# A change to a kernel

A Trainium2 kernel in Tile for eight cores. Each change is traced through the code before it is run; then its result is given, and at the end why.

## The inputs

From the reference program:

~~~python
kernel_name = 'mk_adj_ffn_d2_adj_r2_3270ae'
~~~

The reference program's inputs, by name, type and shape, before any split over the cores:

~~~text
x: bfloat16 [2048, 128]
adj: bfloat16 [2048, 2048]
L0_gnn_W_proj: bfloat16 [128, 128]
L0_gnn_b_proj: bfloat16 [128]
L0_gnn_W_gcn: bfloat16 [128, 128]
L0_gnn_b_gcn: bfloat16 [128]
L0_ffn_Wg: bfloat16 [128, 8]
L0_ffn_bg: bfloat16 [8]
L0_ffn_bias: bfloat16 [8]
L0_ffn_W1: bfloat16 [8, 128, 256]
L0_ffn_b1: bfloat16 [8, 256]
L0_ffn_W2: bfloat16 [8, 256, 128]
L0_ffn_b2: bfloat16 [8, 128]
L1_gnn_w: bfloat16 [128, 128]
L1_ffn_ln1_w: bfloat16 [128]
L1_ffn_ln2_w: bfloat16 [128]
L1_ffn_wq: bfloat16 [128, 128]
L1_ffn_wk: bfloat16 [64, 128]
L1_ffn_wv: bfloat16 [64, 128]
L1_ffn_wo: bfloat16 [128, 128]
L1_ffn_router_w: bfloat16 [8, 128]
L1_ffn_w1: bfloat16 [8, 341, 128]
L1_ffn_w2: bfloat16 [8, 128, 341]
L1_ffn_w3: bfloat16 [8, 341, 128]
~~~

## The kernel

This version passes the check below. Parts that the changes do not touch are left out, as marked.

~~~python
import numpy as np
import ml_dtypes
import concourse.bass as bass
from concourse import mybir
BF = mybir.dt.bfloat16
F32 = mybir.dt.float32
FR = mybir.dt.float32r
F16 = mybir.dt.float16
ALU = mybir.AluOpType
ACTF = mybir.ActivationFunctionType
GROUPS = [list(range(8))]
HIDB = [(0, 128), (128, 128), (256, 85)]
# ... lines 13 to 19 left out
def _tables():
    inv = 1.0 / 10000.0 ** (np.arange(0, 32, 2, dtype=np.float32) / 32)
    fr = np.outer(np.arange(2048, dtype=np.float32), inv)
    emb = np.concatenate([fr, fr], axis=-1)
# ... lines 24 to 42 left out
    for g in range(2):
        pk[g * 32:g * 32 + 32, g * 32:g * 32 + 32] = np.eye(32)
        pk[g * 32:g * 32 + 32, 64 + g * 32:64 + g * 32 + 32] = rot.T
    sel = np.zeros((128, 2, 2, 2, 96), np.float32)
    for g in range(2):
        for rep in range(2):
            c0 = rep * 64 + g * 32
            for d in range(32):
                sel[c0 + d, g, rep, 0, d] = 1.0
                sel[c0 + d, g, rep, 0, 64 + d] = 1.0
                sel[c0 + d, g, rep, 1, 32 + d] = 1.0
    cb = np.concatenate([ident, pq, pk, sel.reshape(128, 768)], axis=1).astype(ml_dtypes.bfloat16)
    mask = np.zeros((8, 128, 64), np.float32)
    for r in range(8):
# ... lines 57 to 63 stand in the diff
            pos[r, :, t] = 8 * (128 * t + np.arange(128)) + r
    key = np.concatenate([np.arange(8), 8 * np.arange(16), 128 * np.arange(16)]).astype(np.float32)
    return np.concatenate([rope, mask, pos, np.broadcast_to(key, (8, 128, 40))], axis=2), cb
def kernel(tc, ins, outs):
    nc = tc.nc
    out = outs[0]
    pid = nc.sync.partition_id()
    rope_np, cb_np = _tables()
    rope_d = nc.inline_tensor(rope_np, name="rope_tab")
    cb_d = nc.inline_tensor(cb_np, name="cb_tab")
    import contextlib
    st = contextlib.ExitStack()
    with st:
        ET = mybir.EngineType
        st.enter_context(tc.manual_schedule(engines={ET.PE, ET.Activation, ET.DVE, ET.Pool}))
        P = st.enter_context(tc.sbuf_pool(name="sb", bufs=1))
        SM = st.enter_context(tc.sbuf_pool(name="smalls", bufs=1))
        psum = {}
        early = contextlib.ExitStack()
        E = early.enter_context(tc.sbuf_pool(name="early", bufs=1))
        st.callback(lambda: wst.close())
        def phase(**tags):
            if psum:
                psum["st"].close()
            psum["st"] = contextlib.ExitStack()
            psum["n"] = psum.get("n", 0) + 1
            psum["pool"] = psum["st"].enter_context(tc.psum_pool(name=f"ps{psum['n']}", bufs=1))
            psum["tags"] = tags
            if "wbank" in tags:
                psum["wb"] = psum["pool"].tile([128, 512], F32, name="wbank")
        def bank(tag, dt=F32):
            cols, bufs = psum["tags"][tag]
# ... lines 96 to 104 stand in the diff
        nc.scalar.preload_act_table_set("exp_and_others")
        nc.scalar.dma_start(out=ident_t[:], in_=cb_d[:, 0:128])
        ident = ident_t[:]
        wproj = P.tile([128, 128], BF, name="wproj")
        nc.scalar.dma_start(out=wproj[:], in_=ins["L0_gnn_W_proj"][:, :])
        bproj = P.tile([128, 128], BF, name="bproj")
        nc.scalar.dma_start(out=bproj[:], in_=ins["L0_gnn_b_proj"][:].partition_broadcast(128))
        xo = P.tile([128, 2, 128], BF, name="xo")
        nc.sync.dma_start(
            out=xo[:],
            in_=ins["x"].rearrange("(t p r) d -> r p t d", t=2, p=128)[bass.ds(pid, 1)].rearrange("o p t d -> (o p) t d"),
        )
        arow = E.tile([128, 2, 2048], BF, name="arow")
        adjv = ins["adj"].rearrange("(t p r) j -> r t p j", t=2, p=128)
# ... lines 119 to 124 left out
        for i, k in enumerate(("L1_ffn_w1", "L1_ffn_w3")):
            src = ins[k][0]
# ... lines 127 to 129 left out
        wgb = P.tile([128, 8], BF, name="wgb")
        W1 = E.tile([128, 8, 256], BF, name="W1")
        W2 = E.tile([128, 8, 2, 128], BF, name="W2")
        cb = P.tile([128, 1152], BF, name="cb")
        bgpad = P.tile([128, 128], BF, name="bgpad")
        b2pad = P.tile([128, 1024], BF, name="b2pad")
        ones = P.tile([128, 128], BF, name="ones")
        mhalf = P.tile([128, 2], F32, name="mhalf")
        eps5 = P.tile([128, 4], F32, name="eps5")
        nc.vector.memset(ones[:], 1.0)
# ... lines 140 to 143 left out
        nc.vector.memset(bgpad[:], 0.0)
        nc.vector.memset(b2pad[:], 0.0)
        nc.sync.dma_start(out=gb16[:, 0], in_=ins["L0_gnn_W_gcn"][:, :])
        nc.sync.dma_start(out=bgpad[0:1, :], in_=ins["L0_gnn_b_gcn"][None, :])
        ln2 = P.tile([128, 1], BF, name="ln2")
        nc.sync.dma_start(out=ln2[:], in_=ins["L1_ffn_ln2_w"][:, None])
        nc.sync.dma_start(out=w2n[:], in_=ins["L1_ffn_w2"][0])
        nc.sync.dma_start(out=wgb[:], in_=ins["L0_ffn_Wg"][:, :])
        bg = P.tile([128, 2, 8], BF, name="bg")
        nc.sync.dma_start(out=bg[:, 0], in_=ins["L0_ffn_bg"][:].partition_broadcast(128))
        nc.sync.dma_start(out=bg[:, 1], in_=ins["L0_ffn_bias"][:].partition_broadcast(128))
        b1r = P.tile([8, 256], BF, name="b1r")
        nc.sync.dma_start(out=b1r[:], in_=ins["L0_ffn_b1"][:, :])
        nc.sync.dma_start(out=b2pad[0:1, :], in_=ins["L0_ffn_b2"].rearrange("e d -> (e d)")[None, :])
        nc.sync.dma_start(out=gb16[:, 1], in_=ins["L1_gnn_w"][:, :])
        nc.sync.dma_start(out=cb[:], in_=cb_d[:, 128:1280])
        ln1 = P.tile([128, 1], BF, name="ln1")
        nc.sync.dma_start(out=ln1[:], in_=ins["L1_ffn_ln1_w"][:, None])
        wqn = P.tile([128, 128], BF, name="wqn")
        nc.sync.dma_start(out=wqn[:], in_=ins["L1_ffn_wq"][:, :])
        wkn = P.tile([64, 128], BF, name="wkn")
        nc.sync.dma_start(out=wkn[:], in_=ins["L1_ffn_wk"][:, :])
        wvn = P.tile([64, 128], BF, name="wvn")
        nc.sync.dma_start(out=wvn[:], in_=ins["L1_ffn_wv"][:, :])
        won = P.tile([128, 128], BF, name="won")
        nc.sync.dma_start(out=won[:], in_=ins["L1_ffn_wo"][:, :])
        rwn = P.tile([8, 128], BF, name="rwn")
        nc.sync.dma_start(out=rwn[:], in_=ins["L1_ffn_router_w"][:, :])
        rope = P.tile([128, 618], F32, name="rope")
        nc.sync.dma_start(out=rope[:], in_=rope_d[bass.ds(pid, 1)].rearrange("o p c -> (o p) c"))
        msk = rope[:, 512:576]
        vbuf = P.tile([128, 16, 128], FR, name="vbuf")
        wexp = P.tile([128, 1152], BF, name="wexp")
        wg = P.tile([128, 8], FR, name="wg")
        gw = P.tile([128, 2, 128], F32, name="gw")
        wgcn, wl1 = gw[:, 0], gw[:, 1]
        def rstd(src, eps, name, r=None):
            v = SM.tile([128, 2], F32, name=name + "v")
            r = r or SM.tile([128, 2], F32, name=name + "r")
            bias = {1e-5: eps5[:, 0:1], 1e-6: eps5[:, 1:2], 0.0: 0.0}[eps]
            nc.scalar.activation(v[:], src, ACTF.Ln, bias=bias)
            nc.scalar.activation(r[:], v[:], ACTF.Exp, scale=-0.5)
            return r
        def stats(x, name, mv=None):
            s6 = SM.tile([128, 2, 6], F32, name=name + "s6")
            mv = mv or SM.tile([128, 2, 2], F32, name=name + "mv")
            for t in range(2):
                nc.vector.bn_stats(s6[:, t], x[:, t])
                nc.vector.bn_aggr(mv[:, t], s6[:, t])
            return mv
        def normed(x, mv, scale, name, dt=F32):
            y = P.tile([128, 2, 128], dt, name=name)
            for t in range(2):
                nc.vector.tensor_scalar(y[:, t], x[:, t], mv[:, t, 0:1], scale[:, t:t + 1], ALU.subtract, ALU.mult)
            return y
        def flip(y, name, dts):
            ps = small()
            for t in range(2):
                nc.tensor.transpose(ps[:, t * 128:t * 128 + 128], y[:, t], identf[:])
            rs = []
            for i, dt in enumerate(dts):
                r = P.tile([128, 256], dt, name=name + str(i))
                if i:
                    nc.vector.tensor_copy(r[:], ps[:, 0:256])
                else:
                    nc.scalar.copy(r[:], ps[:, 0:256])
                rs.append(r)
            return rs
        def gather(dst, src, pattern="R p f -> S p R f"):
            with tc.collective(replica_groups=GROUPS, shared_outs=[dst], sems=1) as cc:
                (recv,) = cc.sems
                inc = cc.remote_dma_broadcast_einops(dst, src, remote_sem=recv, repeat=pattern)
                cc.wait_inc(recv, inc, acquire=[dst])
# ... lines 217 to 219 left out
        identf = P.tile([128, 128], F32, name="identf")
        nc.vector.tensor_copy(identf[:], ident)
        mv0 = stats(xo, "ln0")
        v0 = SM.tile([128, 2], F32, name="v0")
        nc.vector.tensor_scalar(v0[:], mv0[:, :, 1], 1e-5, None, ALU.add)
        r0 = SM.tile([128, 2], F32, name="r0")
        nc.gpsimd.tensor_tensor(r0[:], v0[:], mhalf[:], ALU.pow)
        nmean = SM.tile([128, 2], F32, name="nmean")
        nc.vector.tensor_scalar(nmean[:], mv0[:, :, 0], -1.0, None, ALU.mult)
        pw = small()
        nc.tensor.matmul(pw[:, 0:128], ones[:], wproj[:], start=True, stop=True)
        wsum = P.tile([128, 128], F32, name="wsum")
        nc.scalar.copy(wsum[:], pw[:, 0:128])
        px = small(BF)
        for t in range(2):
            nc.tensor.transpose(px[:, t * 128:t * 128 + 128], xo[:, t], ident)
        xT = P.tile([128, 256], BF, name="xT")
        nc.vector.tensor_copy(xT[:], px[:, 0:256])
        ps = small()
        hp = P.tile([128, 2, 128], F32, name="hp")
        for t in range(2):
            nc.tensor.matmul(ps[:, t * 128:t * 128 + 128], xT[:, t * 128:t * 128 + 128], wproj[:], start=True, stop=True)
        for t in range(2):
            nc.vector.scalar_tensor_tensor(hp[:, t], wsum[:], nmean[:, t:t + 1], ps[:, t * 128:t * 128 + 128], ALU.mult, ALU.add)
        for t in range(2):
            nc.vector.scalar_tensor_tensor(hp[:, t], hp[:, t], r0[:, t:t + 1], bproj[:], ALU.mult, ALU.add)
        h2 = P.tile([128, 256], FR, name="h2")
        nc.scalar.activation(h2[:], hp[:].rearrange("p t d -> p (t d)"), ACTF.Tanh)
        h2all = E.tile([128, 8, 256], FR, name="h2all")
        gather(h2all[:], h2[:])
# ... lines 250 to 258 stand in the diff
        vs = []
        for c in range(4):
            half = c // 2
            v = bank("chunk", BF)[:].rearrange("p (r i) -> p r i", r=4)
            for k in range(4):
                for t in range(2):
# ... lines 265 to 278 stand in the diff
        fl0 = SM.tile([1, 1], mybir.dt.int32, name="fl0")
        for t in range(2):
            dump = E.tile([128, 2048], BF, name="dump", bufs=1)
            nc.vector.tensor_scalar(dump[:], arow[:, t], 0.0, 0.0, ALU.is_gt, ALU.add, accum_out=cnt[:, t:t + 1])
        nc.vector.tensor_scalar(badf[:], cnt[:], 350.5, None, ALU.is_gt)
        nc.vector.tensor_max(bad0[:], badf[:, 0:1], badf[:, 1:2])
        def top350():
            kf = E.tile([128, 2048], F32, name="kf")
            mk_ = E.tile([128, 2048], BF, name="mk")
            am = E.tile([128, 2, 2048], BF, name="am")
            th = E.tile([128, 4], F32, name="th")
            for t in range(2):
                dump = E.tile([128, 2048], BF, name="dump", bufs=1)
                nc.vector.tensor_scalar(kf[:], arow[:, t].bitcast(mybir.dt.int16), 0.0, 16437.0, ALU.max, ALU.min)
                nc.vector.memset(th[:, 0:1], 0.0)
                for bit in range(14, -1, -1):
                    nc.vector.tensor_scalar(th[:, 1:2], th[:, 0:1], float(1 << bit), None, ALU.add)
                    nc.vector.tensor_scalar(dump[:], kf[:], th[:, 1:2], 0.0, ALU.is_ge, ALU.add, accum_out=th[:, 2:3])
                    nc.vector.tensor_scalar(th[:, 2:3], th[:, 2:3], 349.5, float(1 << bit), ALU.is_gt, ALU.mult)
                    nc.vector.tensor_add(th[:, 0:1], th[:, 0:1], th[:, 2:3])
                nc.vector.tensor_scalar(dump[:], kf[:], th[:, 0:1], 0.0, ALU.is_gt, ALU.add, accum_out=th[:, 2:3])
                nc.vector.tensor_scalar(th[:, 3:4], th[:, 2:3], -1.0, 350.0, ALU.mult, ALU.add)
                nc.vector.tensor_scalar(mk_[:], kf[:], th[:, 0:1], None, ALU.is_equal)
                nc.vector.memset(am[:, t], 1.0)
                nc.vector.tensor_tensor_scan(kf[:], am[:, t], mk_[:], 0.0, ALU.mult, ALU.add)
                nc.vector.scalar_tensor_tensor(mk_[:], kf[:], th[:, 3:4], mk_[:], ALU.is_le, ALU.mult)
                nc.vector.tensor_add(mk_[:], mk_[:], dump[:])
                nc.vector.tensor_mul(am[:, t], arow[:, t], mk_[:])
            for c in range(4):
                v = bank("chunk", BF)[:].rearrange("p (r i) -> p r i", r=4)
                for k in range(4):
                    for t in range(2):
                        src = am[:, t, c // 2 * 1024:c // 2 * 1024 + 1024].rearrange("p (m r) -> p r m", r=8)[:, c % 2 * 4 + k]
# ... lines 312 to 325 stand in the diff
        lnf = P.tile([128, 2], F32, name="lnf")
        nc.vector.tensor_copy(lnf[:, 1:2], ln2[:])
        ln2 = lnf[:, 1:2]
        pw = small(BF)
        for i in range(2):
            for b, (h0, hn) in enumerate(HIDB):
                nc.tensor.transpose(pw[:, i * 342 + h0:i * 342 + h0 + hn], w13[0:hn, i, b], ident[0:hn, 0:hn])
        pw2 = small(BF)
        for b, (h0, hn) in enumerate(HIDB):
            nc.tensor.transpose(pw2[0:hn, b * 128:b * 128 + 128], w2n[:, h0:h0 + hn], ident)
        for i in range(2):
            nc.scalar.activation(wexp[:, i * 384:i * 384 + 341], pw[:, i * 342:i * 342 + 341], ACTF.Copy, scale=ln2)
        nc.scalar.copy(wexp[:, 768:1024], pw2[:, 0:256])
        nc.scalar.copy(wexp[0:85, 1024:1152], pw2[0:85, 256:384])
        wall = P.tile([128, 8, 1152], BF, name="wall")
        gather(wall[:], wexp[:])
        nc.gpsimd.tensor_copy(wl1, gb16[:, 1])
        nc.gpsimd.memset(vbuf[:, :, 64:128].bitcast(F32), 1.0)
        x1 = P.tile([128, 2, 128], F32, name="x1")
        pagg = {}
# ... lines 346 to 383 stand in the diff
            rep = SM.tile([128, 2, 8], F32, name=name + "rep")
            ex = SM.tile([128, 2, 8], F32, name=name + "ex")
            c = SM.tile([128, 2, 8], F32, name=name + "c")
            z = SM.tile([128, 2, 2], F32, name=name + "z")
            for t in range(2):
                nc.vector.max(m8[:, t], lg[:, t])
            nc.vector.tensor_sub(d[:], lg[:], m8[:, :, 0:1].broadcast_to((128, 2, 8)))
            if eps:
                nc.scalar.activation(ex[:], d[:], ACTF.Tanh, scale=0.5)
            else:
                nc.scalar.activation(ex[:], d[:], ACTF.Exp)
            during()
            nc.vector.memset(m8[:, :, 2:8], 3.0e38)
            for t in range(2):
                nc.vector.match_replace(rep[:, t], m8[:, t], lg[:, t], -3.0e38)
            nc.vector.tensor_tensor(rep[:], rep[:], lg[:], ALU.not_equal)
            mid()
            if eps:
                nc.vector.tensor_scalar(d[:], ex[:], -1.0, 1.0, ALU.mult, ALU.add)
                nc.vector.reciprocal(d[:], d[:])
                nc.vector.scalar_tensor_tensor(ex[:], ex[:], 1.0, d[:], ALU.add, ALU.mult)
                nc.vector.reduce_sum(z[:, :, 1], ex[:], axis=mybir.AxisListType.X)
            nc.vector.tensor_mul(c[:], rep[:], ex[:])
            nc.vector.reduce_sum(z[:, :, 0], c[:], axis=mybir.AxisListType.X)
            if eps:
                nc.vector.scalar_tensor_tensor(z[:, :, 0], z[:, :, 1], eps, z[:, :, 0], ALU.mult, ALU.add)
            rz = SM.tile([128, 2, 1], F32, name=name + "rz")
            nc.vector.reciprocal(rz[:, :, 0], z[:, :, 0])
            nc.vector.tensor_mul(c[:], c[:], rz[:].broadcast_to((128, 2, 8)))
            return c
        phase(small=(512, 3), py=(512, 4), wbank=(512, 1))
        pw = small()
        for b in range(2):
            nc.tensor.matmul(pw[:, b * 8:b * 8 + 8], b1r[:].rearrange("e (p b) -> e b p", b=2)[:, b], ident[0:8, 0:8], start=True, stop=True)
        b1T = P.tile([128, 2, 8], F32, name="b1T")
# ... lines 419 to 425 stand in the diff
        hTs = {}
        def up0(e):
            ph = small()
            for b in range(2):
                nc.tensor.matmul(ph[:, b * 256:b * 256 + 256], W1[:, e].rearrange("p (q b) -> p b q", b=2)[:, b], xh1T[:], start=True, stop=True)
            hT = E.tile([128, 2, 256], F16, name="hT", bufs=3)
            for b in range(2):
                nc.scalar.activation(hT[:, b], ph[:, b * 256:b * 256 + 256], ACTF.Relu, bias=b1T[:, b, e:e + 1])
            hTs[e] = hT
        pys = {}
        def down0(e):
            py = bank("py")
            pys[e] = py
            for t in range(2):
                nc.tensor.matmul(py[:, t * 128:t * 128 + 128], ones[:], b2pad[:, e * 128:e * 128 + 128], start=True, stop=False)
                for b in range(2):
                    nc.tensor.matmul(py[:, t * 128:t * 128 + 128], hTs[e][:, b, t * 128:t * 128 + 128], W2[:, e, b],
                                     start=False, stop=b == 1)
        up0(0)
        ps = small()
        for t in range(2):
            nc.tensor.matmul(ps[:, t * 8:t * 8 + 8], xh1r[:, t * 128:t * 128 + 128], wg[:], start=True, stop=True)
        lg = SM.tile([128, 2, 8], F32, name="lg0")
        for t in range(2):
            nc.vector.tensor_add(lg[:, t], ps[:, t * 8:t * 8 + 8], bgs[:])
        up0(1)
        c0 = top2(lg, "g0", 0.0)
        acc = x1
        for e in range(8):
# ... lines 455 to 458 left out
            nacc = E.tile([128, 2, 128], F32, name="acc0", bufs=2) if e < 7 else P.tile([128, 2, 128], F32, name="x2")
            for t in range(2):
                nc.vector.scalar_tensor_tensor(nacc[:, t], py[:, t * 128:t * 128 + 128], c0[:, t, e:e + 1], acc[:, t],
                                               ALU.mult, ALU.add)
# ... lines 463 to 466 left out
        phase(small=(512, 5), wbank=(512, 1))
        early.close()
        wst = contextlib.ExitStack()
        W = wst.enter_context(tc.sbuf_pool(name="wk", bufs=2))
        warm(3)
        di = rstd(deg[:], 0.0, "di")
        dg1 = SM.tile([128, 2], F32, name="dg1")
        mv2 = stats(x2, "ln2")
        r2 = rstd(mv2[:, :, 1], 1e-5, "ln2")
# ... lines 476 to 478 left out
        nc.scalar.copy(zt[:, 0], zf[:])
# ... lines 480 to 482 left out
        nc.vector.tensor_copy(lnf[:, 0:1], ln1[:])
        ln1 = lnf[:, 0:1]
# ... lines 485 to 489 left out
        woT = P.tile([64, 2, 128], FR, name="woT")
        rwT = P.tile([128, 8], F32, name="rwT")
        pw = small()
        nc.tensor.matmul(pw[:, 0:256], wqn[:], cb[:, 0:256], start=True, stop=True)
        nc.scalar.activation(wqT[:], pw[:, 0:256], ACTF.Copy, scale=ln1)
        pw = small()
        nc.tensor.matmul(pw[:, 0:128], wkn[:], cb[0:64, 256:384], start=True, stop=True)
        nc.tensor.matmul(pw[:, 128:192], wvn[:], ident[0:64, 0:64], start=True, stop=True)
        nc.scalar.activation(wkvT[:], pw[:, 0:192], ACTF.Copy, scale=ln1)
        pw = small()
# ... lines 500 to 502 left out
        nc.scalar.copy(woT[:].rearrange("p e o -> p (e o)"), pw[0:64, 0:256])
        nc.scalar.activation(rwT[:], pw[:, 256:264], ACTF.Copy, scale=ln2)
        warm(7)
        x2m = P.tile([128, 2, 128], F32, name="x2m")
        nc.gpsimd.tensor_scalar(x2m[:], x2[:], -1.0, None, ALU.add)
        ps = small()
        for k in range(16):
            half, r8 = k // 8, k % 8
            for l in range(2):
                nc.tensor.matmul(ps[:, 0:256], zall[:, r8, l, half * 128:half * 128 + 128], AT[k // 4][:, k % 4],
                                 start=k + l == 0, stop=k == 15 and l == 1)
                if k == 0 and l == 0:
                    for ll in range(2):
                        for t in range(2):
                            nc.tensor.matmul(ps[:, t * 128:t * 128 + 128], zt[:, ll, t], ident, start=False, stop=False,
                                             skip_group_check=True)
        hgT = P.tile([128, 256], F32, name="hgT")
        nc.scalar.copy(hgT[:, 0:128], ps[:, 0:128])
        nc.vector.tensor_copy(hgT[:, 128:256], ps[:, 128:256])
        ps = small()
# ... lines 523 to 525 left out
        for t in range(2):
            o = ps[:, t * 128:t * 128 + 128]
            nc.tensor.matmul(o, hgT[:, t * 128:t * 128 + 128], wl1, start=True, stop=True)
        for t in range(2):
            nc.scalar.activation(eu[:, t], ps[:, t * 128:t * 128 + 128], ACTF.Exp, scale=di[:, t:t + 1])
        for t in range(2):
            nc.vector.tensor_scalar(rl[:, t], ps[:, t * 128:t * 128 + 128], di[:, t:t + 1], 0.0, ALU.mult, ALU.max)
        nc.vector.tensor_add(rl[:], rl[:], x2m[:])
        nc.vector.scalar_tensor_tensor(x3[:], eu[:], 1.0, rl[:], ALU.min, ALU.add)
        warm(7)
        mv3 = stats(x3, "ln3")
        r3 = rstd(mv3[:, :, 1], 1e-5, "ln3")
        s3l = SM.tile([128, 2], F32, name="s3l")
        s3 = SM.tile([128, 2], F32, name="s3")
        nc.scalar.activation(s3l[:], mv3[:, :, 1], ACTF.Ln, scale=1.0 + 1e-6, bias=eps5[:, 2:3])
        nc.scalar.activation(s3[:], s3l[:], ACTF.Exp, scale=-0.5)
        ht = normed(x3, mv3, s3, "ht")
        (hTt,) = flip(ht, "hTt", [F32])
        xl = normed(x3, mv3, r3, "xl")
        xs = P.tile([128, 2, 128], F32, name="xs")
        nc.gpsimd.tensor_add(xs[:], xl[:], x3[:])
        pk = small()
        nc.tensor.matmul(pk[:, 0:256], wkvT[:, 0:128], hTt[:], start=True, stop=True)
        k1 = P.tile([64, 2, 256], F32, name="k1")
        kT = P.tile([64, 2, 256], BF, name="kT")
        def km(ap):
            return ap.rearrange("p (k m) -> p m k", k=16)
        def mk(ap):
            return ap.rearrange("p (m k) -> p m k", k=16)
        nc.vector.tensor_mul(k1[:, 0], pk[0:64, 0:256], rope[0:64, 0:256])
        nc.vector.tensor_mul(k1[:, 1], pk[64:128, 0:256], rope[64:128, 256:512])
# ... lines 557 to 570 stand in the diff
        pv = small()
        for t in range(2):
            nc.tensor.matmul(pv[:, t * 64:t * 64 + 64], hTt[:, t * 128:t * 128 + 128], wkvT[:, 128:192], start=True, stop=True)
        vt = P.tile([128, 2, 64], FR, name="vt")
        nc.scalar.copy(vt[:].rearrange("p t d -> p (t d)"), pv[:, 0:128])
        with tc.collective(replica_groups=GROUPS, shared_outs=[vbuf[:, :, 0:64]], sems=1) as cc:
            (recv,) = cc.sems
            inc = 0
            for t in range(2):
                inc += cc.remote_dma_broadcast_einops(
                    vbuf[:, t * 8:t * 8 + 8, 0:64], vt[:, t, :], remote_sem=recv, repeat="R (b m) d -> S (R m) b d", sizes={"b": 8})
            cc.wait_inc(recv, inc, acquire=[vbuf[:, :, 0:64]])
        q1 = P.tile([128, 512], F32, name="q1")
        qf = P.tile([128, 256], F32, name="qf")
        qhl = P.tile([128, 2, 256], BF, name="qhl")
        nc.vector.tensor_mul(q1[:], pq[:], rope[:, 0:512])
# ... lines 587 to 593 stand in the diff
            for g in range(2):
                for e in range(2):
# ... lines 596 to 674 stand in the diff
            jm = W.tile([128, 8, 16], F32, name="jm", bufs=1)
            nc.vector.tensor_tensor(jm[:], rope[:, 578:586].unsqueeze(2).broadcast_to((128, 8, 16)),
                                    rope[:, 586:602].unsqueeze(1).broadcast_to((128, 8, 16)), ALU.add)
            nc.vector.tensor_tensor(jpos[:].rearrange("p (n k) -> p n k", k=16),
                                    jm[:].rearrange("p r m -> p (r m)").unsqueeze(2).broadcast_to((128, 128, 16)),
# ... lines 680 to 726 stand in the diff
        pf = small()
        for t in range(2):
            nc.tensor.transpose(pf[:, t * 128:t * 128 + 128], fl[:, t], identf[:])
        flTf = P.tile([128, 256], F32, name="flTf")
        flT = P.tile([128, 256], BF, name="flT")
        nc.vector.tensor_copy(flTf[:], pf[:, 0:256])
        nc.vector.tensor_copy(flT[:], flTf[:])
        pg = small()
        for t in range(2):
            nc.tensor.matmul(pg[:, t * 8:t * 8 + 8], flTf[:, t * 128:t * 128 + 128], rwT[:], start=True, stop=True)
        lg = SM.tile([128, 2, 8], F32, name="lg1")
        nc.vector.tensor_copy(lg[:], pg[:, 0:16].rearrange("p (t e) -> p t e", t=2))
        phase(ta=(1024, 2), tg=(512, 2), py1=(512, 2))
        hhs = {}
        gs_ = {}
        def up1(e):
            ta, tg = bank("ta"), bank("tg")
# ... lines 744 to 746 left out
            sg = W.tile([128, 768], BF, name="sg", bufs=3)
            gb = W.tile([128, 256], BF, name="gb", bufs=3)
            nc.scalar.activation(sg[:], ta[:, 0:768], ACTF.Silu)
            nc.scalar.copy(gb[:], ta[:, 768:1024])
            hha = W.tile([128, 512], BF, name="hha", bufs=3)
            hhb = W.tile([128, 256], BF, name="hhb", bufs=3)
            nc.gpsimd.tensor_tensor(hhb[:], sg[:, 512:768], gb[:], ALU.mult)
# ... lines 754 to 757 left out
        def down1(e):
            py = bank("py1")
# ... lines 760 to 770 left out
        acc = x5
        for e in range(8):
# ... lines 773 to 777 left out
            if e < 7:
                nacc = W.tile([128, 2, 128], F32, name="acc1", bufs=2)
            else:
                nacc = P.tile([128, 2, 128], BF, name="xout")
            for t in range(2):
                nc.vector.scalar_tensor_tensor(nacc[:, t], py[:, t * 128:t * 128 + 128], c1[:, t, e:e + 1], acc[:, t],
                                               ALU.mult, ALU.add)
# ... lines 785 to 790 left out
~~~

## The check

Each version is built for the chip and then run in the instruction-level simulator with its race detector on. The run must end, and the outputs must be finite and agree with the reference within bounds. A version can fail by a data race, a semaphore race, a deadlock, NaN or inf, wrong values, a read of memory that it has not written, or a refusal by the build. The simulator fills memory that was never written with NaN and refuses most reads of bytes that still belong to an earlier tile. Tile gives a tile its slot at its first write; tiles of one tag take their slots in the order in which the code first writes them, while other ready work may be reordered; a deadlock over slots is found when the kernel is built.

## Change 1, to the kernel above

~~~diff
--- before.py
+++ after.py
@@ -57,7 +57,7 @@
         for p in range(128):
             for q in range(16):
                 if 8 * (p % 16) + p // 16 <= 8 * q + r:
-                    mask[r, p, q::16] = 1.0
+                    mask[r, p, q::16] = 3.0e38
     pos = np.zeros((8, 128, 2), np.float32)
     for r in range(8):
         for t in range(2):
@@ -96,9 +96,10 @@
             return psum["pool"].tile([128, cols * (2 if dt == BF else 1)], dt, name=tag, bufs=bufs)
         def small(dt=F32):
             return bank("small", dt)
-        def warm(n):
+        def warm(n, to=None):
+            to = to or psum["wb"]
             for _ in range(n):
-                nc.tensor.matmul(psum["wb"][:], ones[:], b2pad[:, 0:512], start=True, stop=True)
+                nc.tensor.matmul(to[:, 0:512], ones[:], b2pad[:, 0:512], start=True, stop=True)
         st.callback(lambda: psum["st"].close())
         phase(small=(512, 3), chunk=(512, 4), wbank=(512, 1))
         ident_t = P.tile([128, 128], BF, name="ident")
@@ -250,9 +251,6 @@
         nc.gpsimd.memset(wexp[:, 1024:1152], 0.0)
         nc.gpsimd.memset(wexp[:, 0:768].rearrange("p (i n) -> p i n", i=2)[:, :, 341:384], 0.0)
         nc.gpsimd.tensor_copy(wgcn, gb16[:, 0])
-        nc.gpsimd.dma_start(out=W1[:], in_=ins["L0_ffn_W1"].rearrange("e d h -> d e h"))
-        nc.gpsimd.dma_start(out=W2[:], in_=ins["L0_ffn_W2"].rearrange("e (p b) d -> p e b d", b=2))
-        nc.gpsimd.tensor_copy(wg[:], wgb[:])
         AT = [P.tile([128, 4, 256], BF, name=f"AT{c}") for c in range(4)]
         FT = [E.tile([128, 4, 256], FR, name=f"FT{c}") for c in range(4)]
         deg = SM.tile([128, 2], F32, name="deg")
@@ -265,14 +263,24 @@
                     src = arow[:, t, half * 1024:half * 1024 + 1024].rearrange("p (m r) -> p r m", r=8)[:, c % 2 * 4 + k]
                     nc.tensor.transpose(v[:, k, t * 128:t * 128 + 128], src, ident)
             vs.append(v)
+        sqs = []
         for c in range(4):
-            (nc.scalar.copy if c % 2 else nc.vector.tensor_copy)(AT[c][:], vs[c])
-            sq = E.tile([128, 4, 256], F32, name="sq", bufs=2)
-            nc.vector.scalar_tensor_tensor(sq[:], AT[c][:], 0.0, AT[c][:], ALU.max, ALU.mult)
-            if c:
-                nc.scalar.activation(FT[c - 1][:], psq[:], ACTF.Tanh)
-            psq = sq
-        nc.scalar.activation(FT[3][:], psq[:], ACTF.Tanh)
+            (nc.scalar.copy if c == 1 else nc.vector.tensor_copy)(AT[c][:], vs[c])
+            sq = E.tile([128, 4, 256], F32, name=f"sq{c % 3}")
+            if c == 1:
+                pos = E.tile([128, 4, 256], BF, name="pos")
+                nc.gpsimd.tensor_scalar(pos[:], AT[c][:], 0.0, None, ALU.max)
+                nc.gpsimd.tensor_tensor(sq[:], pos[:], AT[c][:], ALU.mult)
+            else:
+                nc.vector.scalar_tensor_tensor(sq[:], AT[c][:], 0.0, AT[c][:], ALU.max, ALU.mult)
+            sqs.append(sq)
+            if c == 1:
+                nc.scalar.activation(FT[0][:], sqs[0][:], ACTF.Tanh)
+        for c in (2, 1, 3):
+            nc.scalar.activation(FT[c][:], sqs[c][:], ACTF.Tanh)
+        nc.gpsimd.dma_start(out=W1[:], in_=ins["L0_ffn_W1"].rearrange("e d h -> d e h"))
+        nc.gpsimd.dma_start(out=W2[:], in_=ins["L0_ffn_W2"].rearrange("e (p b) d -> p e b d", b=2))
+        nc.gpsimd.tensor_copy(wg[:], wgb[:])
         cnt = SM.tile([128, 2], F32, name="cnt")
         bad0 = SM.tile([128, 1], BF, name="bad0")
         badf = SM.tile([128, 2], F32, name="badf")
@@ -312,14 +320,12 @@
                         nc.tensor.transpose(v[:, k, t * 128:t * 128 + 128], src, ident)
                 tm = E.tile([128, 4, 256], BF, name="dump", bufs=1)
                 nc.vector.tensor_copy(tm[:], v)
-                sq = E.tile([128, 4, 256], F32, name="sq", bufs=2)
+                sq = E.tile([128, 4, 256], F32, name="sqx", bufs=1)
                 nc.vector.scalar_tensor_tensor(sq[:], tm[:], 0.0, tm[:], ALU.max, ALU.mult)
                 nc.scalar.activation(FT[c][:], sq[:], ACTF.Tanh)
-            nc.scalar.preload_act_table_set("natural_log_exp_and_others")
             agg_a()
             agg_b()
-            stats(x1, "ln1", pagg["mr"][0])
-            rstd(pagg["mr"][0][:, :, 1], 1e-5, "ln1", pagg["mr"][1])
+            nc.scalar.preload_act_table_set("natural_log_exp_and_others")
         def degree(t):
             dump = E.tile([128, 2048], BF, name="dump", bufs=1)
             nc.vector.tensor_scalar(dump[:], arow[:, t], 1.0, 1.0, ALU.mult, ALU.add, accum_out=deg[:, t:t + 1])
@@ -346,38 +352,34 @@
         def agg_a():
             ps = small()
             pagg["ps"] = ps
-            for c in range(4):
+            for i, c in enumerate((0, 2, 1, 3)):
                 for k in range(4):
                     nc.tensor.matmul(ps[:, 0:256], h2all[:, c % 2 * 4 + k, c // 2 * 128:c // 2 * 128 + 128], FT[c][:, k],
-                                     start=c + k == 0, stop=c == 3 and k == 3)
+                                     start=i + k == 0, stop=i == 3 and k == 3)
+        ps1 = []
+        yTs = [P.tile([128, 128], F32, name=f"yT{t}") for t in range(2)]
         def agg_b():
             ps = pagg["ps"]
-            ps1 = small()
-            yTs = []
-            for t in range(2):
-                yT = P.tile([128, 128], F32, name=f"yT{t}")
-                nc.vector.tensor_copy(yT[:], ps[:, t * 128:t * 128 + 128])
-                yTs.append(yT)
-            for t in range(2):
-                nc.tensor.matmul(ps1[:, t * 128:t * 128 + 128], ones[:], bgpad[:], start=True, stop=False)
-                nc.tensor.matmul(ps1[:, t * 128:t * 128 + 128], yTs[t][:], wgcn, start=False, stop=True)
-            for t in range(2):
-                nc.vector.scalar_tensor_tensor(x1[:, t], ps1[:, t * 128:t * 128 + 128], 0.0, xo[:, t], ALU.max, ALU.add)
-        def norm1():
-            mv1 = stats(x1, "ln1")
-            r1 = rstd(mv1[:, :, 1], 1e-5, "ln1")
-            pagg["mr"] = (mv1, r1)
+            for t in range(2):
+                nc.vector.tensor_copy(yTs[t][:], ps[:, t * 128:t * 128 + 128])
+            for t in range(2):
+                nc.tensor.matmul(ps1[0][:, t * 128:t * 128 + 128], ones[:], bgpad[:], start=True, stop=False)
+                nc.tensor.matmul(ps1[0][:, t * 128:t * 128 + 128], yTs[t][:], wgcn, start=False, stop=True)
         agg_a()
         nc.scalar.preload_act_table_set("natural_log_exp_and_others")
+        ps1.append(small())
+        agg_b()
         pfl = small()
         nc.tensor.matmul(pfl[0:1, 0:1], bad0[:], ones[:, 0:1], start=True, stop=True)
-        agg_b()
         nc.vector.tensor_copy(fl0[:], pfl[0:1, 0:1])
-        norm1()
-        mv1, r1 = pagg["mr"]
+        warm(5)
         rv0 = flag(fl0[0:1, 0:1])
         with tc.If(rv0 > 0, preferred_fallthrough_block=True):
             top350()
+        for t in range(2):
+            nc.vector.scalar_tensor_tensor(x1[:, t], ps1[0][:, t * 128:t * 128 + 128], 0.0, xo[:, t], ALU.max, ALU.add)
+        mv1 = stats(x1, "ln1")
+        r1 = rstd(mv1[:, :, 1], 1e-5, "ln1")
         def top2(lg, name, eps, during=lambda: None, mid=lambda: None):
             m8 = SM.tile([128, 2, 8], F32, name=name + "m8")
             d = SM.tile([128, 2, 8], F32, name=name + "d")
@@ -419,7 +421,6 @@
         nc.scalar.copy(b1T[:].rearrange("p b e -> p (b e)"), pw[:, 0:16])
         bgs = P.tile([128, 8], F32, name="bgs")
         nc.vector.tensor_add(bgs[:], bg[:, 0], bg[:, 1])
-        warm(5)
         xh1 = normed(x1, mv1, r1, "xh1")
         xh1T, xh1r = flip(xh1, "xh1T", [F16, FR])
         degree(0)
@@ -557,14 +558,14 @@
         nc.vector.tensor_add(k1[:, 0], k1[:, 0], k1[:, 1])
         nc.scalar.copy(mk(kT[:, 0]), km(k1[:, 0]))
         nc.vector.tensor_sub(mk(kT[:, 1]), km(k1[:, 0]), mk(kT[:, 0]))
-        kst = P.tile([96, 2, 8, 256], BF, name="kst")
-        with tc.collective(replica_groups=GROUPS, shared_outs=[kst[:]], sems=1) as cc:
+        kst = P.tile([98, 2, 8, 256], BF, name="kst")
+        with tc.collective(replica_groups=GROUPS, shared_outs=[kst[0:96]], sems=1) as cc:
             (recv,) = cc.sems
             inc = 0
             for i, l in enumerate((0, 0, 1)):
                 inc += cc.remote_dma_broadcast_einops(kst[i * 32:i * 32 + 32], kT[:, l], remote_sem=recv,
                                                       repeat="R (g d) n -> S d g R n", sizes={"g": 2})
-            cc.wait_inc(recv, inc, acquire=[kst[:]])
+            cc.wait_inc(recv, inc, acquire=[kst[0:96]])
         pq = small()
         for i in range(2):
             nc.tensor.matmul(pq[:, i * 256:i * 256 + 256], wqT[:, i * 128:i * 128 + 128], hTt[:], start=True, stop=True)
@@ -587,7 +588,7 @@
         nc.vector.tensor_add(qf[:], q1[:, 0:256], q1[:, 256:512])
         nc.scalar.copy(qhl[:, 0], qf[:])
         nc.vector.tensor_sub(qhl[:, 1], qf[:], qhl[:, 0])
-        qst = [P.tile([96, 2, 256], BF, name=f"qst{g}") for g in range(2)]
+        qst = [P.tile([98, 2, 256], BF, name=f"qst{g}") for g in range(2)]
         warm(3)
         qps = [small(), small()]
         for l in range(2):
@@ -596,79 +597,77 @@
                     c0_ = 384 + ((2 * g + e) * 2 + l) * 96
                     nc.tensor.matmul(qps[g][0:96, e * 256:e * 256 + 256], cb[:, c0_:c0_ + 96], qhl[:, l],
                                      start=l == 0 and e == 0, stop=l == 1, skip_group_check=True)
-        nc.scalar.copy(qst[0][:].rearrange("p e n -> p (e n)"), qps[0][0:96, :])
-        nc.vector.tensor_copy(qst[1][:].rearrange("p e n -> p (e n)"), qps[1][0:96, :])
+        nc.scalar.copy(qst[0][0:96].rearrange("p e n -> p (e n)"), qps[0][0:96, :])
+        nc.vector.tensor_copy(qst[1][0:96].rearrange("p e n -> p (e n)"), qps[1][0:96, :])
         warm(2)
         phase(sc=(1024, 3), pog=(512, 2))
-        pog = [bank("pog"), bank("pog")]
         scale = float(1.0 / np.sqrt(np.float32(32.0)))
-        kstv = kst[:].rearrange("p g r (m k) -> p g k (r m)", k=16)
-        pend = []
-        def pv_mm(grp, offs, pt):
-            for kb, o in zip(grp, offs):
-                n = 256 - 16 * kb
-                for g in range(2):
-                    nc.tensor.matmul(pog[g][:].rearrange("p (e n) -> p e n", e=2)[:, :, kb * 16:256], vbuf[:, kb],
-                                     pt[:, g, o:o + 2 * n].rearrange("p (e n) -> p e n", e=2),
-                                     start=kb == 0, stop=kb == 15, skip_group_check=True)
-        for grp in [[k] for k in range(8)] + [[8, 9], [10, 11], [12, 13, 14, 15]]:
-            scv = bank("sc")[:].rearrange("p (g n) -> p g n", g=2)
-            off = 0
-            offs = []
-            for kb in grp:
-                n = 256 - 16 * kb
-                for g in range(2):
-                    nc.tensor.matmul(scv[:, g, off:off + 2 * n].rearrange("p (e n) -> p e n", e=2),
-                                     kstv[:, g, kb], qst[g][:, :, kb * 16:256], start=True, stop=True)
-                offs.append(off)
-                off += 2 * n
-            pt = W.tile([128, 2, 512], FR, name="pt", bufs=4)
-            nc.scalar.activation(pt[:, :, 0:off], scv[:, :, 0:off], ACTF.Exp, scale=scale)
-            for kb, o in zip(grp, offs):
-                n = 256 - 16 * kb
-                dv = pt[:, :, o:o + 2 * n].rearrange("p g (e n) -> p g e n", e=2)[:, :, :, 0:16]
-                nc.vector.tensor_tensor(dv, dv, msk.rearrange("p (g e q) -> p g e q", g=2, e=2), ALU.mult)
-            pend.append((grp, offs, pt))
-            if len(pend) == 3:
-                pv_mm(*pend.pop(0))
-        for a in pend:
-            pv_mm(*a)
         lnl = P.tile([64, 512], F32, name="lnl")
-        ok = P.tile([64, 512], F32, name="ok")
-        okc = SM.tile([64, 1], F32, name="okc")
-        bad1 = SM.tile([64, 1], BF, name="bad1")
         li = P.tile([64, 512], F32, name="li")
         yat = P.tile([64, 2, 256], FR, name="yat")
-        for g in range(2):
-            nc.scalar.activation(lnl[g * 32:g * 32 + 32], pog[g][64 + g * 32:96 + g * 32, :], ACTF.Ln)
-        nc.vector.tensor_scalar(ok[:], lnl[:], 60.0, None, ALU.is_le)
-        for g in range(2):
-            gs = slice(g * 32, g * 32 + 32)
-            nc.scalar.activation(li[gs], lnl[gs], ACTF.Exp, scale=-1.0)
-            nc.vector.tensor_mul(yat[gs].rearrange("p e n -> p (e n)"), pog[g][gs, :], li[gs])
-        phase(small=(512, 4), wbank=(512, 1))
-        nc.vector.scalar_tensor_tensor(ok[:], lnl[:], -60.0, ok[:], ALU.is_ge, ALU.mult, accum_out=okc[:])
-        nc.vector.tensor_scalar(bad1[:], okc[:], 511.5, None, ALU.is_lt)
-        fl1 = SM.tile([1, 1], mybir.dt.int32, name="fl1")
-        warm(2)
-        x4 = P.tile([128, 2, 128], F32, name="x4")
-        x5 = P.tile([128, 2, 128], F32, name="x5")
-        ss = SM.tile([128, 2], F32, name="ss")
-        r4 = SM.tile([128, 2], F32, name="r4")
-        junk = P.tile([128, 2, 128], F32, name="junk")
-        def project():
-            ps = small()
+        def attend(rows):
+            pog = [bank("pog"), bank("pog")]
+            kstv = kst[0:rows].rearrange("p g r (m k) -> p g k (r m)", k=16)
+            pend = []
+            def pv_mm(grp, offs, pt):
+                for kb, o in zip(grp, offs):
+                    n = 256 - 16 * kb
+                    for g in range(2):
+                        nc.tensor.matmul(pog[g][:].rearrange("p (e n) -> p e n", e=2)[:, :, kb * 16:256], vbuf[:, kb],
+                                         pt[:, g, o:o + 2 * n].rearrange("p (e n) -> p e n", e=2),
+                                         start=kb == 0, stop=kb == 15, skip_group_check=True)
+            for grp in [[k] for k in range(8)] + [[8, 9], [10, 11], [12, 13, 14, 15]]:
+                scv = bank("sc")[:].rearrange("p (g n) -> p g n", g=2)
+                off = 0
+                offs = []
+                for kb in grp:
+                    n = 256 - 16 * kb
+                    for g in range(2):
+                        nc.tensor.matmul(scv[:, g, off:off + 2 * n].rearrange("p (e n) -> p e n", e=2),
+                                         kstv[:, g, kb], qst[g][0:rows, :, kb * 16:256], start=True, stop=True)
+                    offs.append(off)
+                    off += 2 * n
+                pt = W.tile([128, 2, 512], FR, name="pt", bufs=4)
+                nc.scalar.activation(pt[:, :, 0:off], scv[:, :, 0:off], ACTF.Exp, scale=scale)
+                for kb, o in zip(grp, offs):
+                    n = 256 - 16 * kb
+                    dv = pt[:, :, o:o + 2 * n].rearrange("p g (e n) -> p g e n", e=2)[:, :, :, 0:16]
+                    nc.vector.tensor_tensor(dv, dv, msk.rearrange("p (g e q) -> p g e q", g=2, e=2), ALU.min)
+                pend.append((grp, offs, pt))
+                if len(pend) == 3:
+                    pv_mm(*pend.pop(0))
+            for a in pend:
+                pv_mm(*a)
+            return pog
+        def log_sums(pog):
+            for g in range(2):
+                nc.scalar.activation(lnl[g * 32:g * 32 + 32], pog[g][64 + g * 32:96 + g * 32, :], ACTF.Ln)
+        def divide(pog):
+            for g in range(2):
+                gs = slice(g * 32, g * 32 + 32)
+                nc.scalar.activation(li[gs], lnl[gs], ACTF.Exp, scale=-1.0)
+                nc.vector.tensor_mul(yat[gs].rearrange("p e n -> p (e n)"), pog[g][gs, :], li[gs])
+        def project(ps):
             for t in range(2):
                 for e in range(2):
                     nc.tensor.matmul(ps[:, t * 128:t * 128 + 128], yat[:, e, t * 128:t * 128 + 128], woT[:, e],
                                      start=e == 0, stop=e == 1)
-            psv = ps[:, 0:256].rearrange("p (t d) -> p t d", t=2)
-            nc.vector.tensor_add(x4[:], psv, xl[:])
-            for t in range(2):
-                nc.vector.scalar_tensor_tensor(junk[:, t], x4[:, t], 1.0 / 128.0, x4[:, t], ALU.mult, ALU.mult,
-                                               accum_out=ss[:, t:t + 1])
-            rstd(ss[:], 1e-6, "rm4", r4)
-            nc.vector.tensor_add(x5[:], psv, xs[:])
+        pog = attend(96)
+        warm(4, bank("sc"))
+        okc = SM.tile([64, 1], F32, name="okc")
+        ok = P.tile([64, 512], F32, name="ok")
+        bad1 = SM.tile([64, 1], BF, name="bad1")
+        fl1 = SM.tile([1, 1], mybir.dt.int32, name="fl1")
+        log_sums(pog)
+        nc.gpsimd.tensor_scalar(ok[:], lnl[:], 60.0, 0.0, ALU.abs_max, ALU.add, accum_out=okc[:])
+        nc.gpsimd.tensor_scalar(bad1[:], okc[:], 512 * 60.0, None, ALU.not_equal)
+        divide(pog)
+        phase(small=(512, 3), sc=(1024, 1), pog=(512, 2), wbank=(512, 1))
+        pfl = small()
+        nc.tensor.matmul(pfl[0:1, 0:1], bad1[:], ones[0:64, 0:1], start=True, stop=True)
+        pwo = psum["wb"]
+        project(pwo)
+        nc.vector.tensor_copy(fl1[:], pfl[0:1, 0:1])
         def exact_attention():
             ipos = rope[:, 576:578]
             jpos = W.tile([128, 2048], F32, name="jpos", bufs=1)
@@ -680,47 +679,48 @@
                                     rope[:, 602:618].unsqueeze(1).broadcast_to((128, 128, 16)), ALU.add)
             pen = W.tile([128, 2048], F32, name="pen", bufs=1)
             sb = W.tile([128, 2048], F32, name="sbx", bufs=1)
-            pT = W.tile([128, 16, 128], FR, name="pT", bufs=1)
-            mx = W.tile([128, 4], F32, name="mx", bufs=1)
-            yt = W.tile([128, 2, 64], F32, name="yt", bufs=1)
-            for t in range(2):
-                nc.vector.tensor_scalar(pen[:], jpos[:], ipos[:, t:t + 1], -1.0e30, ALU.is_gt, ALU.mult)
+            mx = W.tile([128, 2, 2, 2], F32, name="mx", bufs=1)
+            mh = W.tile([128, 8], BF, name="mh", bufs=1)
+            nm = W.tile([128, 8, 2], F32, name="nm", bufs=1)
+            for t in range(2):
+                nc.vector.tensor_scalar(pen[:], jpos[:], ipos[:, t:t + 1], -3.0e38, ALU.is_gt, ALU.mult)
                 for g in range(2):
                     for e in range(2):
                         for q in range(4):
                             sx = small()
-                            nc.tensor.matmul(sx[:], qst[g][:, e, t * 128:t * 128 + 128],
-                                             kst[:, g, q * 2:q * 2 + 2, :].rearrange("p r n -> p (r n)"), start=True, stop=True)
-                            nc.vector.scalar_tensor_tensor(sb[:, q * 512:q * 512 + 512], sx[:], scale,
-                                                           pen[:, q * 512:q * 512 + 512], ALU.mult, ALU.add)
-                        nc.vector.reduce_max(mx[:, 0:1], sb[:], axis=mybir.AxisListType.X)
-                        nc.vector.tensor_scalar(mx[:, 1:2], mx[:, 0:1], -1.0, None, ALU.mult)
-                        nc.scalar.activation(sb[:], sb[:], ACTF.Exp, bias=mx[:, 1:2], accum_out=mx[:, 2:3])
-                        nc.vector.reciprocal(mx[:, 3:4], mx[:, 2:3])
-                        sv = sb[:].rearrange("p (n k) -> p k n", k=16)
-                        for q in range(4):
-                            tp_ = small()
-                            for k in range(4):
-                                nc.tensor.transpose(tp_[:, k * 128:k * 128 + 128], sv[:, q * 4 + k], identf[:])
-                            nc.vector.tensor_copy(pT[:, q * 4:q * 4 + 4].rearrange("p k n -> p (k n)"), tp_[:])
-                        ox = small()
-                        for k in range(16):
-                            nc.tensor.matmul(ox[:, 0:64], pT[:, k], vbuf[:, k, 0:64], start=k == 0, stop=k == 15)
-                        nc.vector.tensor_scalar(yt[:, e, g * 32:g * 32 + 32], ox[:, g * 32:g * 32 + 32], mx[:, 3:4], None, ALU.mult)
-                for e in range(2):
-                    yx = small()
-                    nc.tensor.transpose(yx[0:64, 0:128], yt[:, e], identf[:])
-                    nc.vector.tensor_copy(yat[:, e, t * 128:t * 128 + 128], yx[0:64, 0:128])
-            project()
-        project()
-        pfl = small()
-        nc.tensor.matmul(pfl[0:1, 0:1], bad1[:], ones[0:64, 0:1], start=True, stop=True)
-        nc.vector.tensor_copy(fl1[:], pfl[0:1, 0:1])
+                            nc.tensor.matmul(sx[:], qst[g][0:96, e, t * 128:t * 128 + 128],
+                                             kst[0:96, g, q * 2:q * 2 + 2, :].rearrange("p r n -> p (r n)"), start=True, stop=True)
+                            nc.vector.tensor_add(sb[:, q * 512:q * 512 + 512], sx[:], pen[:, q * 512:q * 512 + 512])
+                        nc.vector.reduce_max(mx[:, g, e, t:t + 1], sb[:], axis=mybir.AxisListType.X)
+            mxv = mx[:].rearrange("p g e t -> p (g e t)")
+            nc.vector.tensor_copy(mh[:], mxv)
+            nc.vector.tensor_sub(nm[:, :, 1], mh[:], mxv)
+            nc.vector.tensor_scalar(nm[:, :, 0], mh[:], -1.0, None, ALU.mult)
+            nc.vector.memset(kst[96:98], 1.0)
+            for g in range(2):
+                tp_ = small()
+                for i in range(4):
+                    nc.tensor.transpose(tp_[0:2, i * 128:i * 128 + 128], nm[:, g * 4 + i], identf[:])
+                nc.vector.tensor_copy(qst[g][96:98].rearrange("p e n -> p (e n)"), tp_[0:2, :])
+            pog = attend(98)
+            log_sums(pog)
+            divide(pog)
+            project(pwo)
         rv1 = flag(fl1[0:1, 0:1])
         with tc.If(rv1 > 0, preferred_fallthrough_block=True):
             exact_attention()
+        x4 = P.tile([128, 2, 128], F32, name="x4")
+        x5 = P.tile([128, 2, 128], F32, name="x5")
+        ss = SM.tile([128, 2], F32, name="ss")
+        junk = P.tile([128, 2, 128], F32, name="junk")
+        psv = pwo[:, 0:256].rearrange("p (t d) -> p t d", t=2)
+        nc.vector.tensor_add(x4[:], psv, xl[:])
+        for t in range(2):
+            nc.vector.scalar_tensor_tensor(junk[:, t], x4[:, t], 1.0 / 128.0, x4[:, t], ALU.mult, ALU.mult,
+                                           accum_out=ss[:, t:t + 1])
+        r4 = rstd(ss[:], 1e-6, "rm4")
+        nc.vector.tensor_add(x5[:], psv, xs[:])
         fl = P.tile([128, 2, 128], F32, name="fl")
-        warm(5)
         for t in range(2):
             nc.vector.tensor_scalar(fl[:, t], x4[:, t], r4[:, t:t + 1], None, ALU.mult)
         nc.scalar.preload_act_table_set("silu_and_others")
~~~

### Trace

1. Hunks in order.
 - Mask value 1.0 becomes 3.0e38.
 - `warm` gains a target tile.
 - W1/W2 loads and the `wg` copy move later on Pool.
 - The `sq` buffers become sq0, sq1, sq2; chunk 1 goes to Pool; the Tanh order is 0, 2, 1, 3.
 - `top350` uses tag `sqx` and no longer computes the norm.
 - `agg_a` goes in order 0, 2, 1, 3; `agg_b` writes `ps1[0]`; x1 and its norm come after the If.
 - `kst` and `qst` grow to 98 rows; the collective names rows 0:96.
 - Attention becomes `attend(rows)` with `ALU.min`.
 - The range test moves to Pool.
 - A new PSUM phase has small 3, sc 1, pog 2, wbank 1; `project` writes `pwo`.
 - The exact branch computes maxima, adds two bias rows and reruns `attend(98)`.

2. Mask. `nc.vector.tensor_tensor(dv, dv, msk..., ALU.min)`: a masked place gives min(exp, 0) = 0, since exp is not negative. A kept place gives min(exp, 3.0e38) = exp. 3.0e38 fits fp32. `msk = rope[:, 512:576]` is the only printed use. The two forms agree for ordinary scores.

3. `warm(n, to=None)`. `to or psum["wb"]` asks for the truth of a tile; `r = r or SM.tile(...)` does the same with a tile passed in the old code. `warm(4, bank("sc"))` writes columns 0:512 fp32 = 2048 bytes, one bank of a two-bank tile. sc has 3 slots, and the twelfth tile takes one released by an Exp. In the sc/pog phase `psum["wb"]` belongs to a closed pool, but every printed call there passes `to`.

4. Chunk loop. c=0: DVE writes AT0 and sq0. c=1: ACT copies AT1, Pool writes `pos` and sq1, ACT runs FT0 from sq0. c=2: DVE writes AT2, sq2. c=3: the name is sq0 again, so its first write waits for FT0's Tanh. Can that wait form a cycle? FT0 needs only sq0 and stands on ACT behind the AT1 copy, which needs PE's transposes into chunk bank 1; no DVE chunk-3 work is involved. ACT then runs FT2, FT1, FT3, each with a writer already queued. No cycle.

5. Pool's arithmetic: max(a, 0) in bf16 is exact, and times a in fp32 equals the DVE form. AT and pos are SBUF, so Pool has no PSUM operand. W1, W2 and `wg` are now written after this; their first printed reads are in `up0`, `down0` and the gating matmul, all later in the code.

6. Space in E. Old sq: 2 × 4096. New: 3 × 4096 + 2048 (pos) + 4096 (sqx) = 18432, growth 10240 bytes.
 E: arow 8192, W1 and W2 8192, h2all 8192, FT 16384, dump 4096, kf 8192, mk 4096, am 8192, th 32, hT 3072, acc0 2048, plus 18432 = 89120.
 P as printed, with the hidden declarations (w13, w2n, gb16, zt, zall, eu and others) estimated from their uses, comes to about 120 KB, including wall 18432, vbuf, AT, kst and zall 8192 each. Smalls add about 2 KB.
 The sum is near 211 KB against about 212,800 bytes. It appears to fit, by roughly 2 KB. Hidden tiles keep this from being exact, so it stays a residual risk.

7. `agg_a`: i=0, k=0 has start; i=3, k=3 has stop, with c=3. The middle trip i=1 takes c=2: h2all index 0+k, half 1, with FT[2]; pairing is preserved.
 Smalls: ps, `ps1[0]`, pfl are three tiles in three slots. Inside the If, `agg_a` needs a fourth. Does it wait for ever? ps is released after the two yT copies, which precede the If. `ps1[0]` stays live until x1 is formed. The slot is free.
 Inside the If, `agg_b` rewrites yTs and `ps1[0]`; t=0's group stops before t=1's start clears the bank's bits, the order the Trainium skill's PSUM page requires.

8. x1, mv1 and r1 now come after the If and use `ps1[0]`, written on either path. `normed(x1, mv1, r1, "xh1")` follows. `phase` closes the pool only after the x1 reads are coded. `warm(5)` writes wbank, a separate tile of that phase.

9. kst rows. In the usual path `kst[0:rows]` and `qst[g][0:rows]` with rows=96 touch only rows written by the collective and the qps copies. Rows 96:98 are unread there, so no NaN enters. `acquire=[kst[0:96]]` covers the received rows: three copies of 32.

10. PSUM. First phase: 3 × 2 + 2 = 8 banks. Next: small 3 + sc 2 + pog 2 + wbank 1 = 8. `divide` reads the old pog before `phase` closes. `pwo` is wb; no printed warm hits it between `project` and `psv`.

11. Range test on Pool: `ok` is max(|lnl|, 60), op1 add, `accum_out=okc`. The second scalar 0.0 is the sum's start, as for `cnt`. 512 × 60 = 30720, exact in fp32 in any order, so `not_equal` gives 0 for usual sums; an infinite Ln gives infinity and sets it. All operands are SBUF. Does Pool take `accum_out` and `abs_max`? The printed `accum_out` uses are on DVE and ACT; Pool has only tensor_scalar without it. The Trainium skill does not say. This is open, not a shown fault.

12. pfl: bad1 [64,1] times ones[0:64] gives [1,1], and fl1 is copied before the flag. `project(pwo)` reads yat written by `divide`. Each t has e=0 start, e=1 stop, and t=0 is complete when t=1 clears bits.

13. Exact branch, built even if not taken. sx fits one bank; `mx[:, g, e, t:t+1]` is [128,1]. nm index g*4 + e*2 + t, transposed to columns e*256 + t*128, matches `"p e n -> p (e n)"`. Both writes start at partition 96, a quadrant start. Bias rows multiply ones: -mh + (mh - mx) = -mx before `scale`, which Exp applies to all. The sum is right.
 `attend(98)` with sc of one slot: trip 0 matmul, Exp, trip 1 waits for that Exp; the third trip then runs `pv_mm` of trip 0, needing pt and pog only. pt has 4 slots and pend holds at most 3. No cycle. pog's two slots are fresh in this phase.

14. After the If, `psv` reads `pwo`; x4, ss, r4 and x5 follow, then fl. `rstd` allocates `rm4r` itself. All names exist before their reads; junk and ss are written first here.

15. Weighing: no race, cycle or unwritten read appeared. The riskiest new access is `psv = pwo[...]` across the branch, closed by `project(pwo)` before the If and again within it. What remains is build refusal, from Pool's accumulator form or tight space. A pass is forecast.

Verdict before the run: it passes the check (chance of passing: 66 in 100).

### Result

The version was refused by the build.

~~~text
AssertionError: tensor_scalar on nc.gpsimd: op0=abs_max and op1=add must each be one of bypass, add, subtract, mult, max, min, is_equal, is_gt, is_ge, is_le, is_lt, the Pool engine's TENSOR_SCALAR op set (neuron-cc: NCC_IXCG966 "Instruction engine check failed (Pool)"; a bit-vector op pair is a Vector-engine-only form there, NCC_IBIR766). not_equal and the bit-vector ops run on nc.vector.tensor_scalar; divide, pow, mod and abs_max on neither engine's tensor_scalar
~~~

## Trying a fix

The message names `tensor_scalar` on `nc.gpsimd` with `op0=abs_max` and `op1=add`. That is the line of the change that writes `ok` from `lnl` with 60.0 and 0.0. It says that `abs_max` runs on neither engine's `tensor_scalar`, so moving the line to `nc.vector` would not help. Step 11 left this open. The next line has the same slip: `bad1` uses `ALU.not_equal` on Pool, which the printed op set lacks. A repair must flag every `lnl` outside -60 to 60, and infinities. Pool can do `is_le` against 60.0 and the final `is_lt` against 511.5. The count over 512 columns, with its `accum_out`, goes to the `nc.vector.scalar_tensor_tensor` form of the passing kernel, since Pool's accumulator output is unproven here. It stands after `divide`, as before the change.

~~~diff
--- before.py
+++ after.py
@@ -660,7 +660,8 @@
         fl1 = SM.tile([1, 1], mybir.dt.int32, name="fl1")
         log_sums(pog)
-        nc.gpsimd.tensor_scalar(ok[:], lnl[:], 60.0, 0.0, ALU.abs_max, ALU.add, accum_out=okc[:])
-        nc.gpsimd.tensor_scalar(bad1[:], okc[:], 512 * 60.0, None, ALU.not_equal)
+        nc.gpsimd.tensor_scalar(ok[:], lnl[:], 60.0, None, ALU.is_le)
         divide(pog)
+        nc.vector.scalar_tensor_tensor(ok[:], lnl[:], -60.0, ok[:], ALU.is_ge, ALU.mult, accum_out=okc[:])
+        nc.gpsimd.tensor_scalar(bad1[:], okc[:], 511.5, None, ALU.is_lt)
         phase(small=(512, 3), sc=(1024, 1), pog=(512, 2), wbank=(512, 1))
         pfl = small()
~~~

Both Pool lines now use one listed comparison and no accumulator, and the Vector line is the one that passed before. A good row counts 512, so `bad1` is 0; one bad element gives at most 511. The chain Pool, Vector, Pool forms no cycle, and no new tile is added. The refusal may have hidden a later one: tight SBUF space, the two-row `kst` and `qst` accesses, or the branch's PSUM tiles. That keeps the odds moderate. Chance of passing: 72 in 100.

The patched version passed the check.

The run confirms that the build takes the two single comparisons on Pool and that the outputs agree. It does not show whether Pool takes `accum_out`, nor was the patched version run on a chip. The patch cures the fault for the check. It gives up one part of the change: the 512-column count with its accumulator returns to `nc.vector`, where it runs behind `divide`. No other printed line needs mending.

## Why change 1 failed

The deciding rule comes from the message: each op of a `tensor_scalar` on `nc.gpsimd` must be in the Pool engine's set. The assertion falls when the instruction is built, so neither its values nor its timing matter. Before the change these lines were safe because the whole range test stood on `nc.vector` and used `is_le`, `is_ge` with `mult`, and `is_lt`.

On a chip. The build refuses this version, so no program exists and nothing reaches a chip.

The trace in hindsight. Step 11 reached the deciding line, asked "Does Pool take `accum_out` and `abs_max`?", and left it "open, not a shown fault". Step 15 named "build refusal, from Pool's accumulator form or tight space" as what remained and still forecast a pass. The message names the op, not the accumulator. Step 11 worked out `not_equal` as arithmetic without asking whether Pool accepts it. The printed code gave a warning: before the change Pool's one printed `tensor_scalar` call uses `add`, while `not_equal` appears only on `nc.vector` (`rep`), and `abs_max` nowhere.

Step 5's Pool `tensor_scalar` uses `max`, which is on the list; its `mult` is a `tensor_tensor`, which this list does not govern and which the passing kernel already runs on Pool (`hhb`). Step 6's total for P rests on estimates, but the patched version adds no tile and passed, so the space does fit.

To carry over. When a change moves a `tensor_scalar` to Pool or gives it a new op, check every op against the Pool `TENSOR_SCALAR` set in the message; `abs_max` and `not_equal` are outside it. An op that the passing code never uses on that engine should weigh in the forecast instead of staying open.
